# A change to a kernel

A Trainium2 kernel in raw Bass. Each change is traced through the code before it is run; then its result is given, and at the end why.

## The inputs

From the reference program:

~~~python
kernel_name = 'mk_decoder_preln_d1_seqx_r8_90b70a'
~~~

The reference program's inputs, by name, type and shape:

~~~text
x: float32 [8, 56, 128]
ctx_1024: float32 [8, 1500, 128]
L0_attn_W_kv: float32 [128, 32]
L0_attn_g_kv: float32 [32]
L0_attn_W_kdec: float32 [32, 128]
L0_attn_W_vdec: float32 [32, 128]
L0_attn_W_q: float32 [128, 64]
L0_attn_W_qdec: float32 [64, 128]
L0_attn_W_krope: float32 [128, 512]
L0_attn_W_qrope: float32 [64, 512]
L0_attn_W_o: float32 [128, 128]
L0_xattn_projection: float32 [32, 128]
L0_ffn_W_router: float32 [128, 8]
L0_ffn_W_up: float32 [8, 128, 512]
L0_ffn_W_down: float32 [8, 512, 128]
L0_ffn_W_sh_up: float32 [128, 512]
L0_ffn_W_sh_down: float32 [512, 128]
~~~

## The kernel

This version passes the check below. Parts that the changes do not touch are left out, as marked.

~~~python
from contextlib import ExitStack
import concourse.bass as bass
from concourse import mybir
import numpy as np
F32 = mybir.dt.float32
F32R = mybir.dt.float32r
U32 = mybir.dt.uint32
ALU = mybir.AluOpType
ACT = mybir.ActivationFunctionType
AX_X = mybir.AxisListType.X
B, T, D = 8, 56, 128
H, HD, RD = 16, 8, 32
KVR, QR = 32, 64
L, M = 1500, 32
E, HID = 8, 512
LN_EPS, RMS_EPS, XN_EPS, TOPK_EPS = 1e-5, 1e-6, 1e-6, 1e-6
SLOT = 64
PAIRS = B // 2
QK = HD + RD
HP = H // 2
VW = HD + 1
NT = B * T
GR = 4
CT = -(-L // 128)
GL = CT * 32
CW = D + 2
RING = 2
CHUNKS = HID // 128
NCH = (E + 1) * CHUNKS
# ... lines 30 to 43 stand in the diff
        def sem(name):
            return stack.enter_context(nc.semaphore(name))
# ... lines 46 to 53 stand in the diff
        wdh, wdl = sb("wdh", [128, NCH, 128], F32R), sb("wdl", [128, NCH, 128], F32R)
        stats = sb("stats", [128, 3, PAIRS, 6])
        mv = sb("mv", [128, 3, PAIRS, 2])
# ... lines 57 to 66 left out
        vv = sb("vv", [128, B, HP, 2 * VW])
        rt = [sb(f"rt{i}", [128, H, RD]) for i in range(2)]
        qtok = sb("qtok", [128, H, SLOT])
# ... lines 70 to 73 left out
        mx = sb("mx", [128, 2, HP])
        pr = sb("pr", [128, HP, 2, SLOT])
        pT = sb("pT", [128, HP, 128])
        rs = sb("rs", [128, H])
        at = sb("at", [128, H, HD])
        atT = sb("atT", [128, 128])
        x1 = sb("x1", [128, PAIRS, 128])
        y2 = sb("y2", [128, 128])
        y2T = sb("y2T", [128, 128])
# ... lines 83 to 90 stand in the diff
        y3 = sb("y3", [128, 128])
        y3T = sb("y3T", [128, PAIRS, 128])
        y3h, y3l = sb("y3h", [128, PAIRS, 128], F32R), sb("y3l", [128, PAIRS, 128], F32R)
        gate = sb("gate", [128, 3, PAIRS, E])
        top = sb("top", [128, PAIRS, 8])
        topi = sb("topi", [128, PAIRS, 8], U32)
        topf = sb("topf", [128, PAIRS, 2])
        tden = sb("tden", [128, 3, PAIRS])
        sel = sb("sel", [128, 5, PAIRS, E])
        RA = stack.enter_context(nc.psum_tensor("RA", [128, 2, 512], F32))
        RB = stack.enter_context(nc.psum_tensor("RB", [128, 2, 512], F32))
        M0 = stack.enter_context(nc.psum_tensor("M0", [128, 512], F32))
        X0 = stack.enter_context(nc.psum_tensor("X0", [128, 512], F32))
        C0 = stack.enter_context(nc.psum_tensor("C0", [128, 512], F32))
# ... lines 105 to 152 stand in the diff
                sp.dma_start(ctxtv[:, b % RING, :, :], ctx_tr[b]).then_inc(s_ct[b % RING], 16)
            def context_n(b):
                if b >= RING:
                    sp.wait_ge(S["cl"], b - RING + 1)
                sp.dma_start(ctxn[:, b % RING, :], ctx_nat[b]).then_inc(s_cn[b % RING], 16)
            def weights(k):
                if k >= 2:
                    sp.wait_ge(S["wl"], k - 1)
                src = w_up if k < NPC else w_down
# ... lines 162 to 171 stand in the diff
                context_n(b)
                for _ in range((0, 2, 0, 3, 0, 3, 0, 4)[b]):
# ... lines 174 to 182 stand in the diff
                return a[:, b // 2, (b % 2) * SLOT:(b % 2) * SLOT + SLOT]
            def ctx_scores(b):
                pe.wait_ge(s_ct[b % RING], 16 * (b // RING + 1))
                if b >= 1:
                    pe.wait_ge(S["rf"], b)
                for g in range(GR):
                    mm = pe.matmul(C0[M * g:M * (g + 1), 0:GL], col("proj"), ctxtv[:, b % RING, g, :], start=True, stop=True)
                mm.then_inc(S["cs"], 1)
            def ctx_sums(b, half):
                if half == 0:
                    pe.wait_ge(S["rfs"], b + 1)
                    pe.wait_ge(S["cl"], b + 1)
# ... lines 195 to 203 stand in the diff
                if p >= 1:
                    pe.wait_ge(S["smk"], 2 * p)
                for g in range(2):
                    mm = pe.matmul(RA[:, g, 0:8 * QK], qcT[:, p, :], wqc[:, g * 8 * QK:(g + 1) * 8 * QK], start=True, stop=True)
# ... lines 208 to 213 stand in the diff
                for g in range(2):
                    pe.matmul(key_heads(g)[:, :, HD:QK], yT[:, p, :], col("krope")[:, g * 256:(g + 1) * 256], start=True, stop=True)
            def content_keys(p):
                for g in range(2):
                    mm = pe.matmul(key_heads(g)[:, :, 0:HD], kvnT[:, p, :], p32[:, g * 64:(g + 1) * 64], start=True, stop=True)
                mm.then_inc(S["pk"], 1)
            def heads_turned(p):
                pe.wait_ge(S["atn"], p + 1)
                pe.transpose(M0[:, 144:272], at[:, :, :].rearrange("p h d -> p (h d)"), ident).then_inc(S["atp"], 1)
            def attn_out(p):
                pe.wait_ge(S["atT"], p + 1)
                pe.matmul(M0[:, 272:400], atT[:, :], col("wo"), start=True, stop=True).then_inc(S["wo"], 1)
            def y2_transpose(p):
                pe.wait_ge(S["y2"], p + 1)
                if p >= 1:
                    pe.wait_ge(S["y3T"], 2 * p)
                pe.transpose(X0[:, 0:128], y2[:, :], ident).then_inc(S["y2tp"], 1)
            def query_features(p):
                pe.wait_ge(S["y2T"], p + 1)
                pe.matmul(X0[0:M, 128:256], col("proj"), y2T[:, :], start=True, stop=True).then_inc(S["rfqp"], 1)
            def cross_out(p):
                pe.wait_ge(S["rfq"], p + 1)
                pe.wait_ge(S["kvs"], 2 * p + 2)
                for i in range(2):
                    mm = pe.matmul(X0[i * SLOT:(i + 1) * SLOT, 256:256 + D + 1], rfq[:, i * SLOT:(i + 1) * SLOT],
                                   kvs[:, 2 * p + i, :], start=True, stop=True)
                mm.then_inc(S["xo"], 1)
# ... lines 241 to 246 stand in the diff
                pe.wait_ge(S["y1"], p + 1)
                mm = pe.transpose(M0[:, p * 128:(p + 1) * 128], y1[:, p, :], ident)
            mm.then_inc(S["yT"], 1)
            pe.wait_ge(S["qc"], 1)
            for p in range(PAIRS):
                mm = pe.matmul(X0[:, p * KVR:(p + 1) * KVR], yT[:, p, :], col("wkv"), start=True, stop=True)
            mm.then_inc(S["kvtok"], 1)
            pe.matmul(RA[0:QR, 0, :], col("wq"), yT[:, :, :].rearrange("p q t -> p (q t)"), start=True, stop=True).then_inc(S["kvtok"], 1)
            pe.wait_ge(s_inB, 48)
# ... lines 256 to 259 left out
            for p in range(PAIRS):
                mm = pe.transpose(M0[0:KVR, p * 128:(p + 1) * 128], kvn[:, p, :], ident)
            mm.then_inc(S["kvtp"], 1)
            pe.wait_ge(S["kvnT"], 2)
            content_keys(0)
            wv = p32[:, H * HD:2 * H * HD].rearrange("p (j o d) -> p j o d", j=HP, o=2)
            for b in range(B):
                for o in range(2):
# ... lines 268 to 290 stand in the diff
                                      ktok[:, 2 * j:2 * j + 2, :].rearrange("p h d -> p (h d)"), ident)
                mm.then_inc(S["ktp"], 1)
                ctx_scores(2 * p + 1)
                if p >= 2:
                    y3_transpose(p - 2)
                pe.wait_ge(S["qT"], p + 1)
                pe.wait_ge(S["kT"], p + 1)
                for o in range(2):
                    r = slice(64 * o, 64 * o + SLOT)
                    for j in range(HP):
                        for i in range(2):
                            mm = pe.matmul(RA[i * SLOT:(i + 1) * SLOT, o, j * T:(j + 1) * T],
                                           qT[r, j, i * SLOT:(i + 1) * SLOT], kT[r, j, i * SLOT:i * SLOT + T],
                                           start=True, stop=True)
                    mm.then_inc(S["sc"], 1)
                    if o == 0:
# ... lines 307 to 323 stand in the diff
                if p >= 1:
                    pe.wait_ge(S["x1"], p)
                for j in range(HP):
                    for i in range(2):
# ... lines 328 to 367 stand in the diff
                down(c)
                if c + 4 < NCH:
                    up(c + 4)
                if c == 4:
                    pe.wait_ge(S["cmb"], 1)
# ... lines 373 to 391 stand in the diff
                act.wait_ge(S[after], n)
                act.activation(dst, src, ACT.Copy, scale=scale).then_inc(S[done], 1)
            def flat(a):
                return a.rearrange("p a b -> p (a b)")
            def ctx_exp(b):
                act.wait_ge(S["cs"], b + 1)
                if b >= 1:
                    act.wait_ge(S["rft"], b)
                act.activation(rf[:, :], C0[:, 0:GL], ACT.Exp,
                               scale=float(D) ** -0.5).then_inc(S["rf"], 1)
# ... lines 402 to 408 stand in the diff
                act.activation((wuh if k < NPC else wdh)[:, j * PIECE:(j + 1) * PIECE, :], wraw[:, k % 2, :, :],
                               ACT.Copy).then_inc(S["wh"], 1)
            def y3_copies(p):
                copy(y3T[:, p, :], X0[:, 0:128], "y3tp", p + 1, "y3T")
                copy(y3h[:, p, :], X0[:, 0:128], "y3tp", p + 1, "y3T")
            def query_exp(p):
                act.wait_ge(S["rfqp"], p + 1)
                if p >= 1:
                    act.wait_ge(S["xo"], p)
                act.activation(rfq[:, :], X0[0:M, 128:256], ACT.Exp, scale=float(D) ** -0.5).then_inc(S["rfq"], 1)
            ctx_exp(0)
            copy(flat(yT[:, :, :]), M0[:, :], "yT", 1, "qc")
# ... lines 421 to 435 stand in the diff
                if p >= 1:
                    copy(y2T[:, :], X0[:, 0:128], "y2tp", p, "y2T")
                ctx_exp(2 * p + 1)
# ... lines 439 to 460 stand in the diff
            def relu(c):
                act.wait_ge(S["up"], c + 1)
                if c >= 2:
                    act.wait_ge(S["h"], c - 1)
                act.activation(rl[c % 2], ubank[c % 4][:, 0:NT], ACT.Relu).then_inc(S["rl"], 1)
            def hidden_high(c):
                act.wait_ge(S["h"], c + 1)
                if c >= 4:
                    act.wait_ge(S["dn"], c - 3)
                act.activation(hh[:, c % 4, :], hf[:, c % 4, :], ACT.Copy).then_inc(S["hh"], 1)
            relu(0)
            act.wait_ge(S["lg"], 1)
            act.activation(gate[:, 0, :, :], M0[:, 0:PAIRS * E].rearrange("p (q e) -> p q e", q=PAIRS), ACT.Exp,
                           scale=-1.0).then_inc(S["en"], 1)
            for c in range(1, NCH):
                relu(c)
# ... lines 477 to 505 stand in the diff
                j = k % NPC
                low(l[:, j * PIECE:(j + 1) * PIECE, :], wraw[:, k % 2, :, :], h[:, j * PIECE:(j + 1) * PIECE, :], "wl")
            def ln_power(k, p):
# ... lines 509 to 523 left out
            def add_expert(e):
                pool.wait_ge(S["ot"], e)
                if e == 1:
                    pool.wait_ge(S["acc0"], 1)
                else:
                    pool.wait_ge(S["accp"], e - 1)
                pool.tensor_tensor(accv, accv, ot[:, e % 2, :].rearrange("p (b t) -> p b t", b=B),
                                   ALU.add).then_inc(S["accp"], 1)
            for c in range(NCH):
                if on_pool(c):
                    pool.wait_ge(S["hh"], c + 1)
                    if c >= 4:
                        pool.wait_ge(S["dn"], c - 3)
# ... lines 537 to 540 left out
        def _(v):
            count = {}
            def step(ins, name):
                ins.then_inc(S[name], 1)
                count[name] = count.get(name, 0) + 1
            def own(name):
                v.wait_ge(S[name], count[name])
            def bcast(a, shape):
                return a.unsqueeze(len(a.shape)).broadcast_to(shape)
            def high(dst, src):
                return v.tensor_copy(dst, src)
            def low(dst, src, h):
                return v.tensor_tensor(dst, src, h.bitcast(F32), ALU.subtract)
            def ctx_high(b):
# ... lines 555 to 561 stand in the diff
                    own("rfs")
                step(v.transpose(rft[:, :, :].rearrange("p j m -> p (j m)"), rf[:, :]), "rft")
                if b >= 1:
                    v.wait_ge(S["ck"], b)
                own("rft")
                step(high(rfs[:, :, 0, :], rft[:, :, :]), "fh")
                own("fh")
# ... lines 569 to 575 stand in the diff
            def ln_stats(x, k, p):
                step(v.bn_stats(stats[:, k, p, :], x), "ln_stat")
                own("ln_stat")
                step(v.bn_aggr(mv[:, k, p, :], stats[:, k, p, :]), "ln_stat")
            def ln_eps(k, p0, p1):
                own("ln_stat")
# ... lines 582 to 588 stand in the diff
            v.wait_ge(S["ln_pow"], 1)
            for p in range(PAIRS):
                step(ln_apply(y1[:, p, :], xin[:, p, :], 0, p), "y1")
            v.wait_ge(S["kvtok"], 1)
            step(v.tensor_copy(kvt[:, :, :].rearrange("p a b -> p (a b)"), X0[:, 0:PAIRS * KVR]), "kvcp")
            own("kvcp")
            step(v.tensor_tensor(kvsq[:, :, :], kvt[:, :, :], kvt[:, :, :], ALU.mult), "kvsq")
            own("kvsq")
            step(v.tensor_reduce(kvss[:, :], kvsq[:, :, :], AX_X, ALU.add), "kvss")
            own("kvss")
# ... lines 599 to 605 stand in the diff
            def heads(region):
                return region[:, :, 0:8 * QK].rearrange("p g (h d) -> p g h d", h=8)
            def rotate(region, tok, t1, t2, source, done, n):
                src = heads(region)
                th = tok[:, :, :].rearrange("p (g h) d -> p g h d", g=2)
                c4 = [128, 2, 8, RD]
                half = [128, 2, 8, RD // 2]
# ... lines 613 to 621 left out
            def attn_norm(p):
                v.wait_ge(S["pv"], p + 1)
                a = M0[:, 0:HP * 2 * VW].rearrange("p (h d) -> p h d", h=H)
                step(v.reciprocal(rs[:, :], a[:, :, HD]), "rsum")
                own("rsum")
                if p >= 1:
                    v.wait_ge(S["atp"], p)
                step(v.tensor_tensor(at[:, :, :], a[:, :, 0:HD], bcast(rs[:, :], [128, H, HD]), ALU.mult), "atn")
# ... lines 630 to 640 left out
            def residual2(p):
                v.wait_ge(S["xo"], p + 1)
                step(v.tensor_scalar(den[:, 0:1], X0[:, 256 + D:257 + D], XN_EPS * float(M) ** 0.5, None, ALU.add), "den")
                own("den")
                step(v.reciprocal(den[:, 1:2], den[:, 0:1]), "drec")
                own("drec")
                step(v.scalar_tensor_tensor(out=x2[:, p, :], in0=X0[:, 256:256 + D], scalar=den[:, 1:2], in1=x1[:, p, :],
                                            op0=ALU.mult, op1=ALU.add), "x2")
                own("x2")
                ln_stats(x2[:, p, :], 2, p)
                ln_eps(2, p, p + 1)
            def norm3(p):
                v.wait_ge(S["ln_pow"], 2 * p + 3)
# ... lines 654 to 672 stand in the diff
                if p == 0:
                    v.wait_ge(S["v"], 1)
                    for o in range(2):
                        src = M0[64 * o:64 * o + 64, :].rearrange("p (b j d) -> p b j d", b=B, j=HP)
                        ins = v.tensor_copy(vv[64 * o:64 * o + 64, :, :, o * VW:o * VW + HD], src)
                    step(ins, "vv")
# ... lines 679 to 685 left out
                wide = [128, HP, T]
                for o in range(2):
                    v.wait_ge(S["sc"], 2 * p + o + 1)
                    step(v.tensor_tensor(sm[:, o, :, :], RA[:, o, 0:HP * T].rearrange("p (j t) -> p j t", j=HP),
                                         col("mask").unsqueeze(1).broadcast_to(wide), ALU.add), "smk")
                    own("smk")
# ... lines 692 to 697 stand in the diff
                    residual2(p - 1)
                if p >= 2:
                    y3_low(p - 2)
# ... lines 701 to 713 left out
            def hidden(c):
                v.wait_ge(S["rl"], c + 1)
                if c >= 4:
                    v.wait_ge(S["hh"], c - 3)
# ... lines 718 to 720 left out
            def hidden_low(c):
                if on_pool(c):
                    return
                v.wait_ge(S["hh"], c + 1)
                if c >= 4:
                    v.wait_ge(S["dn"], c - 3)
                step(low(hl[:, c % 4, :], hf[:, c % 4, :], hh[:, c % 4, :]), "hlv")
            def tok(a):
                return a.rearrange("p (b t) -> p b t", b=B)
            def expert_out(e):
                v.wait_ge(S["dn"], CHUNKS * (e + 1))
# ... lines 732 to 748 stand in the diff
                own("one")
                step(v.reciprocal(gate[:, 2, :, :], gate[:, 1, :, :]), "prbs")
            def choose_top():
                own("prbs")
                for p in range(PAIRS):
                    step(v.max(top[:, p, :], gate[:, 2, p, :]), "topv")
                own("topv")
                for p in range(PAIRS):
                    step(v.max_index(topi[:, p, :], top[:, p, :], gate[:, 2, p, :]), "topx")
            def choose_share():
                own("topx")
                step(v.tensor_copy(topf[:, :, :], topi[:, :, 0:2]), "topf")
                step(v.tensor_tensor(tden[:, 0, :], top[:, :, 0], top[:, :, 1], ALU.add), "dsum")
                own("dsum")
                step(v.tensor_scalar(tden[:, 1, :], tden[:, 0, :], TOPK_EPS, None, ALU.add), "dsum")
# ... lines 764 to 767 left out
                for k in range(2):
                    step(v.tensor_tensor(sel[:, k, :, :], iota, bcast(topf[:, :, k], shape), ALU.is_equal), "selc")
            def choose_weights():
                own("selc")
                for k in range(2):
                    step(v.tensor_tensor(sel[:, 2 + k, :, :], sel[:, k, :, :], bcast(top[:, :, k], shape), ALU.mult), "selc")
                own("selc")
                step(v.tensor_tensor(sel[:, 0, :, :], sel[:, 2, :, :], sel[:, 3, :, :], ALU.add), "selc")
# ... lines 776 to 801 stand in the diff
    inv_freq = 1.0 / 10000.0 ** (np.arange(0, RD, 2, dtype=np.float32) / RD)
    freqs = np.outer(np.arange(T, dtype=np.float32), inv_freq)
    cos, sin = np.zeros((2, SLOT, RD), np.float32), np.zeros((2, SLOT, RD), np.float32)
    cos[:, :T] = np.cos(np.concatenate([freqs, freqs], -1))
    sin[:, :T] = np.sin(np.concatenate([-freqs, freqs], -1))
    return {
        "ident": np.eye(128, dtype=np.float32), "mask": mask.reshape(128, T), "cos": cos.reshape(128, RD),
        "sin": sin.reshape(128, RD), "iota": np.tile(np.arange(E, dtype=np.float32), (128, 1)),
    }
def kernel(x, ctx_1024, L0_attn_W_kv, L0_attn_g_kv, L0_attn_W_kdec, L0_attn_W_vdec, L0_attn_W_q, L0_attn_W_qdec,
# ... lines 812 to 823 left out
    pack128 = np.concatenate([parts[k] for k in W128], 1)
    wqcat = np.concatenate([a["L0_attn_W_qdec"].reshape(QR, H, HD), a["L0_attn_W_qrope"].reshape(QR, H, RD)], 2)
    pack32 = np.concatenate([a["L0_attn_W_kdec"], a["L0_attn_W_vdec"], a["L0_attn_g_kv"].reshape(KVR, 1)], 1)
# ... lines 827 to 829 left out
    ctx_nat = c.reshape(B, GR, CT, 32, CW).transpose(0, 1, 3, 2, 4).reshape(B, 128, CT * CW)
    ctx_tr = c[:, :, :D].transpose(0, 2, 1).reshape(B, D, GR, GL)
    up = np.concatenate([a["L0_ffn_W_sh_up"][None], a["L0_ffn_W_up"]], 0).reshape(E + 1, D, CHUNKS, 128)
    down = np.concatenate([a["L0_ffn_W_sh_down"][None], a["L0_ffn_W_down"]], 0).reshape(NCH, 128, D)
    arrays = {
        "pack128": pack128, "wqcat": wqcat.reshape(QR, H * QK), "pack32": pack32, "ctx_nat": ctx_nat, "ctx_tr": ctx_tr,
        "w_up": up.transpose(1, 0, 2, 3).reshape(D, NCH, 128), "w_down": down.transpose(1, 0, 2),
    }
    arrays = {k: np.ascontiguousarray(v) for k, v in arrays.items()}
# ... lines 839 to 844 stand in the diff
~~~

## The check

Each version is built for the chip and then run in the instruction-level simulator with its race detector on. The run must end, and the outputs must be finite and agree with the reference within bounds. A version can fail by a data race, a semaphore race, a deadlock, NaN or inf, wrong values, a read of memory that it has not written, or a refusal by the build. The simulator fills memory that was never written with NaN and refuses most reads of bytes that still belong to an earlier tile.

## Change 1, to the kernel above

~~~diff
--- before.py
+++ after.py
@@ -30,14 +30,16 @@
 PIECE = 6
 NPC = NCH // PIECE
 PPP = 2 * NPC // PAIRS
+WARM = 3
 NEG = -3.0e38
 W128 = dict(ident=128, xpad=PAIRS * 128, wkv=KVR, wq=QR, proj=M, krope=H * RD, wo=D, router=E, mask=T, cos=RD, sin=RD, iota=E)
 COL = {}
 for _k, _n in W128.items():
     COL[_k] = (sum(v for v in list(W128.values())[:len(COL)]), _n)
-N_A = sum(W128[k] for k in ("ident", "xpad", "wkv", "wq", "proj"))
+N_X = sum(W128[k] for k in ("ident", "xpad"))
+N_A = N_X + sum(W128[k] for k in ("wkv", "wq", "proj"))
 N_W = sum(W128.values())
-def decoder_layer(nc, pack128, wqcat, pack32, ctx_nat, ctx_tr, w_up, w_down, out):
+def decoder_layer(nc, pack128, wqcat, pack32, ctx_nat, ctx_tr, w_up, w_down, share, out):
     with ExitStack() as stack:
         def sb(name, shape, dt=F32):
             return stack.enter_context(nc.sbuf_tensor(name, shape, dt))
@@ -46,8 +48,7 @@
         pk = sb("pk", [128, N_W])
         wqc = sb("wqc", [QR, H * QK])
         p32 = sb("p32", [KVR, 2 * H * HD + 1])
-        ctxh = sb("ctxh", [128, 2 * CT * CW], F32R)
-        ctxl = sb("ctxl", [128, 2 * CT * CW], F32R)
+        ctxs = sb("ctxs", [128, 2 * CT * 2 * CW], F32R)
         craw = sb("craw", [128, RING * (GR * GL + CT * CW)])
         wraw = sb("wraw", [128, 2, PIECE, 128])
         wuh, wul = sb("wuh", [128, NCH, 128], F32R), sb("wul", [128, NCH, 128], F32R)
@@ -83,8 +84,9 @@
         rfq = sb("rfq", [M, 128])
         rf = sb("rf", [128, GL])
         rft = sb("rft", [128, CT, M])
-        rfsm = sb("rfsm", [128, 1024], F32R)
-        kvl = sb("kvl", [M, D + 1])
+        rfs = sb("rfs", [128, CT, 2, M], F32R)
+        kvl = sb("kvl", [M, 2 * CW])
+        kvh = sb("kvh", [M, 2 * CW])
         kvs = sb("kvs", [M, B, D + 1])
         den = sb("den", [128, 2])
         x2 = sb("x2", [128, PAIRS, 128])
@@ -105,48 +107,48 @@
         K0 = stack.enter_context(nc.psum_tensor("K0", [128, 512], F32))
         cb = craw[:, 0:E * NT].rearrange("p (e t) -> p e t", e=E)
         hf = craw[:, E * NT:(E + 4) * NT].rearrange("p (k t) -> p k t", k=4)
-        hh = ctxh[:, 0:4 * NT].rearrange("p (k t) -> p k t", k=4)
-        hl = ctxl[:, 0:4 * NT].rearrange("p (k t) -> p k t", k=4)
+        hh, hl = (ctxs[:, k * 4 * NT:(k + 1) * 4 * NT].rearrange("p (k t) -> p k t", k=4) for k in range(2))
         rl = [a[:, :, :].rearrange("p h d -> p (h d)")[:, 0:NT] for a in rt]
         ot = qT[:, :, :].rearrange("p j t -> p (j t)")[:, 0:2 * NT].rearrange("p (k t) -> p k t", k=2)
         cT = kT[0:E, 0:4, :]
         acc = kT[:, 4:8, :].rearrange("p q (i t) -> p (q i) t", i=2)
         accv = acc[:, :, 0:T]
         fin = y1
-        cTh, cTl = (rfsm[0:E, k * 512:(k + 1) * 512].rearrange("p (q t) -> p q t", q=PAIRS) for k in range(2))
-        rows = ctxh[0:E, 4 * NT:4 * NT + E * 128].rearrange("p (e t) -> p e t", e=E)
         kvt, kvsq, kvn = (x1[:, k, :].rearrange("p (q d) -> p q d", q=PAIRS) for k in range(3))
-        rfs = rfsm[:, 0:CT * 2 * M].rearrange("p (j k m) -> p j k m", j=CT, k=2)
         ctxn = craw[:, RING * GR * GL:].rearrange("p (r d) -> p r d", r=RING)
         ctxtv = craw[:, 0:RING * GR * GL].rearrange("p (r g t) -> p r g t", r=RING, g=GR)
-        ctxhv, ctxlv = (a[:, :].rearrange("p (r j d) -> p r j d", r=2, j=CT) for a in (ctxh, ctxl))
+        ctxsv = ctxs[:, :].rearrange("p (r j k d) -> p r j k d", r=2, j=CT, k=2)
         ubank = [RA[:, 0, :], RA[:, 1, :], RB[:, 0, :], RB[:, 1, :]]
         obank = [C0[:, :], K0[:, :]]
-        rbank = [M0[:, :], X0[:, :]]
+        fbank = [a[:, 0:256].rearrange("p (q d) -> p q d", q=2) for a in (X0, M0)]
         def on_pool(c):
             return c % 8 in (1, 3, 7)
         def low_count(c):
             return sum(on_pool(k) == on_pool(c) for k in range(c + 1))
         def wait_low(engine, c):
             engine.wait_ge(S["hlp"] if on_pool(c) else S["hlv"], low_count(c))
+        def tiles(b):
+            return ctxn[:, b % RING, :].rearrange("p (j d) -> p j d", j=CT)
         def col(name):
             a, n = COL[name]
             return pk[:, a:a + n]
         ident = col("ident")
         xin = col("xpad").rearrange("p (q d) -> p q d", q=PAIRS)
-        s_inA, s_inB, s_out = sem("s_inA"), sem("s_inB"), sem("s_out")
+        s_x, s_inA, s_inB, s_out = sem("s_x"), sem("s_inA"), sem("s_inB"), sem("s_out")
+        s_share, s_cb = sem("s_share"), sem("s_cb")
         s_cn = [sem(f"s_cn{i}") for i in range(RING)]
         s_ct = [sem(f"s_ct{i}") for i in range(RING)]
         s_w = [sem("s_w0"), sem("s_w1")]
         names = """pads ln_eps ln_stat ln_pow y1 yT qc kvtok kvcp kvsq kvss kvms kvpow kvn kvtp kvnT v vv
             pq pk rq rk qadd kadd qtp ktp qT kT sc smk smx sub prb ptp pT pv rsum atn atp atT wo x1 y2 y2tp y2T
-            rfqp rfq xo den drec x2 y3 y3tp y3T y3l cs rf rft fh rfs ch cl ck kvl kvs wh wl rows lg en one prbs topv topx topf dsum drc selc cmb
-            cmtp cT cts cbp cb up rl h hh hlv hlp dn ot acc0 accd accp ftp fin""".split()
+            rfqp rfq xo den drec x2 y3 y3tp y3T y3l cs rf rft fh rfs ch cl ck kvl kvh kvs wh wl lg en one prbs topv topx topf dsum drc selc cmb
+            cmtp cT up rl h hh hlv hlp dn ot acc0 accd accp ftp fin""".split()
         S = {n: sem("s_" + n) for n in names}
         block = stack.enter_context(nc.Block())
         @block.sync
         def _(sp):
-            sp.dma_start(pk[:, 0:N_A], pack128[:, 0:N_A]).then_inc(s_inA, 16)
+            sp.dma_start(pk[:, 0:N_X], pack128[:, 0:N_X]).then_inc(s_x, 16)
+            sp.dma_start(pk[:, N_X:N_A], pack128[:, N_X:N_A]).then_inc(s_inA, 16)
             def context_t(b):
                 if b >= RING:
                     sp.wait_ge(S["cs"], b - RING + 1)
@@ -162,10 +164,10 @@
                 j = k % NPC
                 sp.dma_start(wraw[:, k % 2, :, :], src[:, j * PIECE:(j + 1) * PIECE, :]).then_inc(s_w[k % 2], 16)
             context_t(0)
-            context_n(0)
             sp.dma_start(pk[:, N_A:N_W], pack128[:, N_A:N_W]).then_inc(s_inB, 16)
             sp.dma_start(wqc[:, :], wqcat).then_inc(s_inB, 16)
             sp.dma_start(p32[:, :], pack32).then_inc(s_inB, 16)
+            context_n(0)
             k = 0
             for b in range(1, B):
                 context_t(b)
@@ -174,9 +176,15 @@
                     weights(k)
                     k += 1
             assert k == 2 * NPC
-            sp.wait_ge(S["fin"], 2)
-            sp.dma_start(out, fin[:, :, :]).then_inc(s_out, 16)
-            sp.wait_ge(s_out, 16)
+            sp.wait_ge(S["cT"], 1)
+            sp.dma_start(share, cT[:, :, :].rearrange("p q (i t) -> p (q i) t", i=2)[:, :, 0:T]).then_inc(s_share, 16)
+            sp.wait_ge(s_share, 16)
+            for e in range(E):
+                sp.dma_start(cb[:, e, :], share[e:e + 1, :, :].rearrange("e b t -> e (b t)").broadcast_to([128, NT])).then_inc(s_cb, 16)
+            for k in range(2):
+                sp.wait_ge(S["fin"], k + 1)
+                sp.dma_start(out[:, 2 * k:2 * k + 2, :], fin[:, 2 * k:2 * k + 2, :]).then_inc(s_out, 16)
+            sp.wait_ge(s_out, 32)
         @block.tensor
         def _(pe):
             def slots(a, b):
@@ -195,9 +203,8 @@
                     if b >= 1:
                         pe.wait_ge(S["kvs"], b)
                 for j in range(half * CT // 2, (half + 1) * CT // 2):
-                    two = rfs[:, j, :, :].rearrange("p k m -> p (k m)")
-                    pe.matmul(K0[0:2 * M, 0:CW], two, ctxhv[:, b % 2, j, :], start=(j == 0), stop=False)
-                    mm = pe.matmul(K0[0:2 * M, 0:CW], two, ctxlv[:, b % 2, j, :], start=False, stop=(j == CT - 1))
+                    mm = pe.matmul(K0[0:2 * M, 0:2 * CW], rfs[:, j, :, :].rearrange("p k m -> p (k m)"),
+                                   ctxsv[:, b % 2, j, :, :].rearrange("p k d -> p (k d)"), start=(j == 0), stop=(j == CT - 1))
                 if half == 1:
                     mm.then_inc(S["ck"], 1)
             def queries(p):
@@ -208,6 +215,13 @@
                 mm.then_inc(S["pq"], 1)
             def key_heads(g):
                 return RB[:, g, 0:8 * QK].rearrange("p (h d) -> p h d", h=8)
+            def queries_turned(p):
+                pe.wait_ge(S["qadd"], p + 1)
+                pe.wait_ge(S["rq"], 3 * (p + 1))
+                for j in range(HP):
+                    mm = pe.transpose(RA[:, j // 4, (j % 4) * 128:(j % 4 + 1) * 128],
+                                      qtok[:, 2 * j:2 * j + 2, :].rearrange("p h d -> p (h d)"), ident)
+                mm.then_inc(S["qtp"], 1)
             def rope_keys(p):
                 if p >= 1:
                     pe.wait_ge(S["pT"], p)
@@ -241,6 +255,10 @@
             def y3_transpose(p):
                 pe.wait_ge(S["y3"], p + 1)
                 pe.transpose(X0[:, 0:128], y3[:, :], ident).then_inc(S["y3tp"], 1)
+            pe.wait_ge(S["pads"], 1)
+            for _ in range(WARM):
+                pe.matmul(K0[:, :], vv[:, 0:2, :, :].rearrange("p b j d -> p (b j d)")[:, 0:128],
+                          vv[:, :, :, :].rearrange("p b j d -> p (b j d)")[:, 0:512], start=True, stop=True)
             pe.wait_ge(s_inA, 16)
             ctx_scores(0)
             for p in range(PAIRS):
@@ -268,23 +286,8 @@
                     mm = pe.matmul(M0[64 * o:64 * o + 64, b * 64:(b + 1) * 64], slots(kvnT, b), wv[:, :, o, :],
                                    start=True, stop=True)
             mm.then_inc(S["v"], 1)
-            for p in range(PAIRS):
-                if p >= 1:
-                    queries(p)
-                    rope_keys(p)
-                    content_keys(p)
-                if p >= 1:
-                    ctx_scores(2 * p)
-                    heads_turned(p - 1)
-                    attn_out(p - 1)
-                pe.wait_ge(S["qadd"], p + 1)
-                pe.wait_ge(S["rq"], 3 * (p + 1))
-                for j in range(HP):
-                    mm = pe.transpose(RA[:, j // 4, (j % 4) * 128:(j % 4 + 1) * 128],
-                                      qtok[:, 2 * j:2 * j + 2, :].rearrange("p h d -> p (h d)"), ident)
-                mm.then_inc(S["qtp"], 1)
-                if p >= 1:
-                    ctx_sums(2 * p - 1, 1)
+            queries_turned(0)
+            for p in range(PAIRS):
                 pe.wait_ge(S["kadd"], p + 1)
                 for j in range(HP):
                     mm = pe.transpose(RB[:, j // 4, (j % 4) * 128:(j % 4 + 1) * 128],
@@ -307,17 +310,20 @@
                         ctx_sums(2 * p, 0)
                 if p >= 1:
                     y2_transpose(p - 1)
-                if p >= 1:
                     query_features(p - 1)
                 ctx_sums(2 * p, 1)
                 if p >= 1:
                     cross_out(p - 1)
+                if p < PAIRS - 1:
+                    queries(p + 1)
                 pe.wait_ge(S["prb"], 2 * (p + 1))
                 for j in range(HP):
                     mm = pe.transpose(RB[:, j // 4, (j % 4) * 128:(j % 4 + 1) * 128],
                                       pr[:, j, :, :].rearrange("p o t -> p (o t)"), ident)
                 mm.then_inc(S["ptp"], 1)
                 ctx_sums(2 * p + 1, 0)
+                if p < PAIRS - 1:
+                    queries_turned(p + 1)
                 pe.wait_ge(S["pT"], p + 1)
                 if p == 0:
                     pe.wait_ge(S["vv"], 1)
@@ -328,40 +334,48 @@
                         mm = pe.matmul(M0[i * SLOT:(i + 1) * SLOT, j * 2 * VW:(j + 1) * 2 * VW],
                                        pT[:, j, i * SLOT:(i + 1) * SLOT], vv[:, 2 * p + i, j, :], start=True, stop=True)
                 mm.then_inc(S["pv"], 1)
+                if p < PAIRS - 1:
+                    rope_keys(p + 1)
+                    content_keys(p + 1)
+                    ctx_scores(2 * p + 2)
+                else:
+                    y3_transpose(p - 1)
+                heads_turned(p)
+                ctx_sums(2 * p + 1, 1)
+                attn_out(p)
             p = PAIRS - 1
-            y3_transpose(p - 1)
-            heads_turned(p)
-            attn_out(p)
-            ctx_sums(2 * p + 1, 1)
             y2_transpose(p)
             query_features(p)
             cross_out(p)
             y3_transpose(p)
             def tokens(a):
                 return a.rearrange("p q (i t) -> p (q i) t", i=2)[:, :, 0:T]
-            def product(bank, wh, wl, xh, xl, first, last):
+            def product_high(bank, wh, wl, xh, first):
                 pe.matmul(bank[:, 0:NT], wh, xh, start=first, stop=False)
-                pe.matmul(bank[:, 0:NT], wh, xl, start=False, stop=False)
-                return pe.matmul(bank[:, 0:NT], wl, xh, start=False, stop=last)
+                pe.matmul(bank[:, 0:NT], wl, xh, start=False, stop=False)
+            def product_low(bank, wh, xl, last):
+                return pe.matmul(bank[:, 0:NT], wh, xl, start=False, stop=last)
             def up(c):
                 if c >= 4:
                     pe.wait_ge(S["h"], c - 3)
-                product(ubank[c % 4], wuh[:, c, :], wul[:, c, :], tokens(y3h[:, :, :]), tokens(y3l[:, :, :]),
-                        True, True).then_inc(S["up"], 1)
+                product_high(ubank[c % 4], wuh[:, c, :], wul[:, c, :], tokens(y3h[:, :, :]), True)
+                if c == 0:
+                    pe.wait_ge(S["y3l"], PAIRS)
+                product_low(ubank[c % 4], wuh[:, c, :], tokens(y3l[:, :, :]), True).then_inc(S["up"], 1)
             def down(c):
                 e, j = divmod(c, CHUNKS)
                 if j == 0 and e >= 2:
                     pe.wait_ge(S["acc0"], 1) if e == 2 else pe.wait_ge(S["ot"], e - 2)
                 pe.wait_ge(S["hh"], c + 1)
+                product_high(obank[e % 2], wdh[:, c, :], wdl[:, c, :], hh[:, c % 4, :], j == 0)
                 wait_low(pe, c)
-                product(obank[e % 2], wdh[:, c, :], wdl[:, c, :], hh[:, c % 4, :], hl[:, c % 4, :],
-                        j == 0, j == CHUNKS - 1).then_inc(S["dn"], 1)
-            pe.wait_ge(S["wl"], 2 * NPC)
-            pe.wait_ge(S["y3l"], PAIRS)
-            up(0)
+                product_low(obank[e % 2], wdh[:, c, :], hl[:, c % 4, :], j == CHUNKS - 1).then_inc(S["dn"], 1)
+            pe.wait_ge(S["y3T"], 2 * PAIRS)
             for p in range(PAIRS):
                 mm = pe.matmul(M0[:, p * E:(p + 1) * E], y3T[:, p, :], col("router"), start=True, stop=True)
             mm.then_inc(S["lg"], 1)
+            pe.wait_ge(S["wl"], 2 * NPC)
+            up(0)
             for c in range(1, 4):
                 up(c)
             for c in range(NCH):
@@ -373,19 +387,10 @@
                     for p in range(PAIRS):
                         mm = pe.transpose(X0[0:E, p * 128:(p + 1) * 128], sel[:, 4, p, :], ident)
                     mm.then_inc(S["cmtp"], 1)
-                if 6 <= c < 6 + E:
-                    e = c - 6
-                    if e == 0:
-                        pe.wait_ge(S["cts"], 2)
-                        pe.wait_ge(S["rows"], 1)
-                    if e >= 2:
-                        pe.wait_ge(S["cb"], e - 1)
-                    pe.matmul(rbank[e % 2][:, 0:NT], rows[:, e, :], tokens(cTh[:, :, :]), start=True, stop=False)
-                    pe.matmul(rbank[e % 2][:, 0:NT], rows[:, e, :], tokens(cTl[:, :, :]), start=False, stop=True).then_inc(S["cbp"], 1)
-            pe.wait_ge(S["accd"], 1)
-            for p in range(PAIRS):
-                mm = pe.transpose(X0[:, p * 128:(p + 1) * 128], acc[:, 2 * p:2 * p + 2, :].rearrange("p b t -> p (b t)"), ident)
-            mm.then_inc(S["ftp"], 1)
+            for p in range(PAIRS):
+                pe.wait_ge(S["accd"], p // 2 + 1)
+                mm = pe.transpose(fbank[p // 2][:, p % 2, :], acc[:, 2 * p:2 * p + 2, :].rearrange("p b t -> p (b t)"), ident)
+                mm.then_inc(S["ftp"], 1)
         @block.scalar
         def _(act):
             def copy(dst, src, after, n, done, scale=1.0):
@@ -402,7 +407,7 @@
             def ctx_low(b):
                 if b >= 1:
                     act.wait_ge(S["kvs"], b)
-                copy(kvl[:, :], K0[M:2 * M, 0:D + 1], "ck", b + 1, "kvl")
+                copy(kvl[:, :], K0[M:2 * M, 0:2 * CW], "ck", b + 1, "kvl")
             def weights_high(k):
                 act.wait_ge(s_w[k % 2], 16 * (k // 2 + 1))
                 j = k % NPC
@@ -421,15 +426,14 @@
             copy(flat(qcT[:, :, :]), RA[0:QR, 0, :], "kvtok", 2, "kvnT")
             act.wait_ge(s_inB, 48)
             copy(flat(kvnT[:, :, :]), M0[0:KVR, :], "kvtp", 1, "kvnT", scale=p32[:, 256:257])
-            for p in range(PAIRS):
-                if p >= 1:
-                    ctx_exp(2 * p)
-                    copy(atT[:, :], M0[:, 144:272], "atp", p, "atT")
+            def turned_queries(p):
                 if p >= 1:
                     act.wait_ge(S["sc"], 2 * p)
                 copy(flat(qT[:, :, :]), flat(RA[:, :, :]), "qtp", p + 1, "qT")
-                if p >= 1:
-                    ctx_low(2 * p - 1)
+            turned_queries(0)
+            for p in range(PAIRS):
+                if p >= 1:
+                    act.wait_ge(S["sc"], 2 * p)
                 copy(flat(kT[:, :, :]), flat(RB[:, :, :]), "ktp", p + 1, "kT")
                 if p >= 2:
                     y3_copies(p - 2)
@@ -439,22 +443,26 @@
                 if p >= 1:
                     query_exp(p - 1)
                 weights_high(PPP * p)
-                act.wait_ge(S["pads"], 1)
+                act.wait_ge(S["pads"], 2)
                 if p >= 1:
                     act.wait_ge(S["ptp"], p)
                 for o in range(2):
                     act.wait_ge(S["sub"], 2 * p + o + 1)
                     act.activation(pr[:, :, o, 0:T], sm[:, o, :, :], ACT.Exp, scale=float(QK) ** -0.5).then_inc(S["prb"], 1)
                 ctx_low(2 * p)
-                weights_high(PPP * p + 1)
                 if p >= 1:
                     act.wait_ge(S["pv"], p)
                 copy(flat(pT[:, :, :]), flat(RB[:, :, :]), "ptp", p + 1, "pT")
+                if p < PAIRS - 1:
+                    turned_queries(p + 1)
+                    ctx_exp(2 * p + 2)
+                else:
+                    y3_copies(p - 1)
+                copy(atT[:, :], M0[:, 144:272], "atp", p + 1, "atT")
+                weights_high(PPP * p + 1)
+                ctx_low(2 * p + 1)
                 weights_high(PPP * p + 2)
             p = PAIRS - 1
-            y3_copies(p - 1)
-            copy(atT[:, :], M0[:, 144:272], "atp", p + 1, "atT")
-            ctx_low(2 * p + 1)
             copy(y2T[:, :], X0[:, 0:128], "y2tp", p + 1, "y2T")
             query_exp(p)
             y3_copies(p)
@@ -477,29 +485,25 @@
                 hidden_high(c - 1)
                 if c == 7:
                     copy(flat(cT[:, :, :]), X0[0:E, :], "cmtp", 1, "cT")
-                if 9 <= c < 9 + E:
-                    e = c - 9
-                    copy(cb[:, e, :], rbank[e % 2][:, 0:NT], "cbp", e + 1, "cb")
             hidden_high(NCH - 1)
         @block.gpsimd
         def _(pool):
             pool.memset(mhalf[:, :], -0.5)
-            pool.memset(vv[:, :, :, :], 0.0)
+            pool.memset(vv[:, :, :, :], 0.0).then_inc(S["pads"], 1)
             pool.memset(qtok[:, :, QK:SLOT], 0.0)
             pool.memset(ktok[:, :, QK:SLOT], 0.0)
             pool.memset(pr[:, :, :, T:SLOT], 0.0).then_inc(S["pads"], 1)
             def power(dst, src, after, n, done):
                 pool.wait_ge(S[after], n)
                 pool.tensor_tensor(dst, src, mhalf[:, 0:src.shape[1]], ALU.pow).then_inc(S[done], 1)
-            pool.wait_ge(S["pads"], 1)
+            pool.wait_ge(S["pads"], 2)
             power(rstd[:, 0, :], vpe[:, 0, :], "ln_eps", 1, "ln_pow")
             power(kvrs[:, :], kvms[:, :], "kvms", 1, "kvpow")
             def low(dst, src, high, done):
                 pool.tensor_tensor(dst, src, high.bitcast(F32), ALU.subtract).then_inc(S[done], 1)
             def ctx_lows(b):
                 pool.wait_ge(S["ch"], b + 1)
-                d = slice((b % 2) * CT * CW, (b % 2 + 1) * CT * CW)
-                low(ctxl[:, d], ctxn[:, b % RING, :], ctxh[:, d], "cl")
+                low(ctxsv[:, b % 2, :, 1, :], tiles(b), ctxsv[:, b % 2, :, 0, :], "cl")
             def weights_low(k):
                 pool.wait_ge(S["wh"], k + 1)
                 h, l = (wuh, wul) if k < NPC else (wdh, wdl)
@@ -555,7 +559,7 @@
                 v.wait_ge(s_cn[b % RING], 16 * (b // RING + 1))
                 if b >= 2:
                     v.wait_ge(S["ck"], b - 1)
-                step(high(ctxh[:, (b % 2) * CT * CW:(b % 2 + 1) * CT * CW], ctxn[:, b % RING, :]), "ch")
+                step(high(ctxsv[:, b % 2, :, 0, :], tiles(b)), "ch")
             def features_split(b):
                 v.wait_ge(S["rf"], b + 1)
                 if b >= 1:
@@ -569,7 +573,9 @@
                 step(low(rfs[:, :, 1, :], rft[:, :, :], rfs[:, :, 0, :]), "rfs")
             def ctx_total(b):
                 v.wait_ge(S["kvl"], b + 1)
-                step(v.tensor_tensor(kvs[:, b, :], K0[0:M, 0:D + 1], kvl[:, :], ALU.add), "kvs")
+                step(v.tensor_tensor(kvh[:, :], K0[0:M, 0:2 * CW], kvl[:, :], ALU.add), "kvh")
+                own("kvh")
+                step(v.tensor_tensor(kvs[:, b, :], kvh[:, 0:D + 1], kvh[:, CW:CW + D + 1], ALU.add), "kvs")
             def y3_low(p):
                 v.wait_ge(S["y3T"], 2 * p + 2)
                 step(low(y3l[:, p, :], y3T[:, p, :], y3h[:, p, :]), "y3l")
@@ -582,7 +588,7 @@
                 step(v.tensor_scalar(vpe[:, k, p0:p1], mv[:, k, p0:p1, 1], LN_EPS, None, ALU.add), "ln_eps")
             def ln_apply(dst, x, k, p):
                 return v.tensor_scalar(dst, x, mv[:, k, p, 0:1], rstd[:, k, p:p + 1], ALU.subtract, ALU.mult)
-            v.wait_ge(s_inA, 16)
+            v.wait_ge(s_x, 16)
             for p in range(PAIRS):
                 ln_stats(xin[:, p, :], 0, p)
             ln_eps(0, 0, PAIRS)
@@ -599,7 +605,7 @@
             step(v.tensor_scalar(kvms[:, :], kvss[:, :], 1.0 / KVR, RMS_EPS, ALU.mult, ALU.add), "kvms")
             v.wait_ge(S["kvpow"], 1)
             step(v.tensor_tensor(kvn[:, :, :], kvt[:, :, :], bcast(kvrs[:, :], [128, PAIRS, KVR]), ALU.mult), "kvn")
-            v.wait_ge(S["pads"], 1)
+            v.wait_ge(S["pads"], 2)
             v.memset(vv[0:64, :, :, HD:HD + 1], 1.0)
             v.memset(vv[64:128, :, :, VW + HD:VW + HD + 1], 1.0)
             ctx_high(0)
@@ -654,19 +660,26 @@
                 if p >= 1:
                     v.wait_ge(S["y3tp"], p)
                 step(ln_apply(y3[:, :], x2[:, p, :], 2, p), "y3")
-            v.wait_ge(s_inB, 48)
-            for p in range(PAIRS):
-                if p >= 1:
-                    attn_norm(p - 1)
-                    v.wait_ge(S["ktp"], p)
+            def turn_queries(p):
+                if p >= 1:
+                    v.wait_ge(S["qtp"], p)
                     own("kadd")
                 rotate(RA, qtok, rt[0], rt[1], "pq", "rq", p + 1)
                 own("rq")
                 step(v.tensor_tensor(qtok[:, :, HD:QK], rt[0][:, :, :], rt[1][:, :, :], ALU.add), "qadd")
+            def turn_keys(p):
                 own("qadd")
+                if p >= 1:
+                    v.wait_ge(S["ktp"], p)
                 rotate(RB, ktok, rt[0], rt[1], "pk", "rk", p + 1)
                 own("rk")
                 step(v.tensor_tensor(ktok[:, :, HD:QK], rt[0][:, :, :], rt[1][:, :, :], ALU.add), "kadd")
+            v.wait_ge(s_inB, 48)
+            turn_queries(0)
+            for p in range(PAIRS):
+                if p >= 1:
+                    attn_norm(p - 1)
+                turn_keys(p)
                 if p >= 1:
                     ctx_total(2 * p - 1)
                 features_split(2 * p)
@@ -692,6 +705,8 @@
                     step(v.tensor_reduce(mx[:, o, :], sm[:, o, :, :], AX_X, ALU.max), "smx")
                     own("smx")
                     step(v.tensor_tensor(sm[:, o, :, :], sm[:, o, :, :], bcast(mx[:, o, :], wide), ALU.subtract), "sub")
+                if p < PAIRS - 1:
+                    turn_queries(p + 1)
                 features_split(2 * p + 1)
                 ctx_total(2 * p)
                 if p >= 1:
@@ -732,17 +747,21 @@
                 if e == 0:
                     step(v.tensor_copy(accv, tok(obank[0][:, 0:NT])), "acc0")
                     return
-                v.wait_ge(S["cb"], e)
+                v.wait_ge(s_cb, 16 * E)
                 if e >= 3:
                     v.wait_ge(S["accp"], e - 2)
-                step(v.tensor_tensor(ot[:, e % 2, :], obank[e % 2][:, 0:NT], cb[:, e - 1, :], ALU.mult), "ot")
-                if e == E:
+                if e < E:
+                    step(v.tensor_tensor(ot[:, e % 2, :], obank[e % 2][:, 0:NT], cb[:, e - 1, :], ALU.mult), "ot")
+                    return
+                v.wait_ge(S["accp"], E - 1)
+                for k in range(2):
+                    t = slice(k * NT // 2, (k + 1) * NT // 2)
+                    half = accv[:, k * B // 2:(k + 1) * B // 2, :]
+                    step(v.tensor_tensor(ot[:, e % 2, t], obank[e % 2][:, t], cb[:, e - 1, t], ALU.mult), "ot")
                     own("ot")
-                    v.wait_ge(S["accp"], E - 1)
-                    step(v.tensor_tensor(accv, accv, tok(ot[:, e % 2, :]), ALU.add), "accd")
+                    step(v.tensor_tensor(half, half, ot[:, e % 2, t].rearrange("p (b t) -> p b t", b=B // 2), ALU.add), "accd")
             shape = [128, PAIRS, E]
             def choose_probs():
-                v.tensor_copy(rows[:, :, :], ident[0:E, 0:E].unsqueeze(2).broadcast_to([E, E, 128])).then_inc(S["rows"], 1)
                 v.memset(acc[:, :, T:SLOT], 0.0)
                 v.wait_ge(S["en"], 1)
                 step(v.tensor_scalar(gate[:, 1, :, :], gate[:, 0, :, :], 1.0, None, ALU.add), "one")
@@ -776,26 +795,20 @@
                 own("selc")
                 own("drc")
                 step(v.tensor_tensor(sel[:, 4, :, :], sel[:, 0, :, :], bcast(tden[:, 2, :], shape), ALU.mult), "cmb")
-            def experts_split():
-                v.wait_ge(S["cT"], 1)
-                step(high(cTh[:, :, :], cT[:, :, :]), "cts")
-                own("cts")
-                step(low(cTl[:, :, :], cT[:, :, :], cTh[:, :, :]), "cts")
             for c in range(NCH):
                 hidden(c)
                 if c >= 1:
                     hidden_low(c - 1)
                 if 2 <= c <= 5:
                     (choose_probs, choose_top, choose_share, choose_weights)[c - 2]()
-                if c == 8:
-                    experts_split()
                 if c % CHUNKS == CHUNKS - 1 and c > CHUNKS:
                     expert_out(c // CHUNKS - 1)
             hidden_low(NCH - 1)
             expert_out(E)
-            v.wait_ge(S["ftp"], 1)
-            step(v.tensor_tensor(fin[:, 0:2, :], X0[:, 0:256].rearrange("p (q d) -> p q d", q=2), x2[:, 0:2, :], ALU.add), "fin")
-            step(v.tensor_tensor(fin[:, 2:4, :], X0[:, 256:512].rearrange("p (q d) -> p q d", q=2), x2[:, 2:4, :], ALU.add), "fin")
+            for k in range(2):
+                v.wait_ge(S["ftp"], 2 * k + 2)
+                step(v.tensor_tensor(fin[:, 2 * k:2 * k + 2, :], fbank[k],
+                                     x2[:, 2 * k:2 * k + 2, :], ALU.add), "fin")
 def _constants():
     mask = np.zeros((2, SLOT, T), np.float32)
     mask[:, :T] = np.where(np.tril(np.ones((T, T), bool)), 0.0, NEG)
@@ -839,6 +852,7 @@
     nc = _bacc.Bacc("TRN2", target_bir_lowering=False, num_devices=1)
     args = [nc.dram_tensor(k, v.shape, mybir.dt.from_np(v.dtype), kind="ExternalInput").ap() for k, v in arrays.items()]
     out = nc.dram_tensor("out", (128, PAIRS, D), F32, kind="ExternalOutput").ap()
-    decoder_layer(nc, *args, out)
+    share = nc.dram_tensor("share", (E, B, T), F32, kind="Internal").ap()
+    decoder_layer(nc, *args, share, out)
     got = _run(nc, [arrays], core_ids=[0]).results[0]["out"]
     return got.reshape(2, SLOT, PAIRS, D).transpose(2, 0, 1, 3)[:, :, :T].reshape(B, T, D)
~~~

### Trace

1. Hunks in order.
- Constants: `WARM`; `N_X` = 128+512 = 640; `share` argument.
- SBUF: `ctxh`/`ctxl` become `ctxs` [128, 6240]; `rfsm` becomes `rfs`; `kvl` widens to 260; `kvh` is new.
- Views: `hh`, `hl` move into `ctxs`; `rows`, `cTh`, `cTl`, `rbank` go; `fbank` on X0/M0.
- Semaphores: `s_x`, `s_share`, `s_cb`, `kvh` arrive; `rows`, `cts`, `cbp`, `cb` go.
- SP: split first load, `context_n(0)` later, `share` round trip, output in halves.
- PE: one 260-wide sum matmul per tile; `queries_turned`; warm matmuls on K0; a rotated loop; split products; `ftp` per pair.
- ACT: `turned_queries`, `ctx_exp`, `atT`, `ctx_low` and one `weights_high` move.
- Pool: `pads` counts to 2. DVE: `turn_queries`/`turn_keys`, `ctx_total`, halved last expert, no `experts_split`.
- Host: DRAM tensor `share` (8, 8, 56).

2. Loads. `ident` and `xpad` arrive under `s_x`. DVE waits `s_x` before `xin`. PE's first `ident` use follows `S["y1"]`, which DVE raises after `s_x`. PE still waits `s_inA` before `proj`. Each read has its load ahead of it.

3. Warm matmuls. Is `vv` written, and is DVE's later memset ordered after these reads? PE waits `pads` 1, attached to the `vv` memset. The operands are [128,128] and [128,512], the output one full bank. DVE writes ones to `vv` only after `v.wait_ge(S["kvtok"], 1)`, raised by a later PE matmul; the Trainium skill (TensorE page) has MATMULs complete in program order. `kvtok` closes it. Users of the other pads wait for 2.

4. Context sums. CT = 12, CW = 130. The moving operand is 2·130 = 260 contiguous columns, 1040 bytes of a 2 KiB bank. Rows 0–31 hold high features times (hi|lo), rows 32–63 low features times the same. `kvh` adds the row groups, and `kvs` adds columns 0:129 and 130:259, so all four products are summed. RAW on `kvh` has `own("kvh")`. Reuse of K0 waits `kvs`; ACT's `ctx_low(b)` waits `kvs` b, so `kvl` and (through `kvl`) `kvh` are free too. `ctx_high(b)` waits `ck` b-1, `ctx_lows` waits `ch`; even and odd slots stay apart. SBUF change is -1024+524+1040 = +540 bytes per partition, small.

5. Rotated loop, RA. At trip p: scores, DVE `smk` 2p+2, then `queries(p+1)`, whose own line waits `smk` 2(p+1). DVE `turn_queries(p+1)` waits `qtp` p+1 and `own("kadd")`, protecting `qtok` and `rt`. `queries_turned(p+1)` waits `qadd` p+2 and `rq` 3(p+2). ACT's copy waits `sc` 2(p+1) for the old `qT`, and the next scores wait `qT` p+2. For p=0 these are `smk` 2, `qtp` 1, `qadd` 2, `sc` 2; at p=3 all are skipped by `p < PAIRS - 1`. The bank always changes owner across a wait.

6. RB, M0, C0, X0. `rope_keys(p+1)` waits `pT` p+1. `turn_keys` has `own("qadd")` and `ktp` p. `heads_turned(p)` waits `atn` p+1, after DVE's M0 reads; `attn_out` waits `atT`; the next `pv` waits `x1`. `ctx_scores(2p+2)` waits `rf` 2p+2. At p=3 `y3_transpose(2)` overwrites X0[:,0:128] after `query_features(2)` waited `y2T` 3, and `y2_transpose(3)` waits `y3T` 6.

7. Can the printed queues lock? Trip 0: PE reaches `queries(1)` after `ctx_sums(0,1)`; DVE passes `sub`, then `turn_queries(1)` gets `pq` 2. ACT's exponentials and `ctx_low(0)` give `prb` and `kvl`; DVE's `features_split(1)` and `ctx_total(0)` give `rfs` 2 and `kvs` 1, so `ctx_sums(1,0)` and `queries_turned(1)` run. ACT copies `pT`, then `qT`; PE does `pv`, keys, `ctx_scores(2)`, and waits `atn` 1. DVE enters trip 1 with `attn_norm(0)`, which needs only `pv` 1. Then `atp`, `atT`, `ck` 2 and `kvl` 2 follow. Trip 2 is alike with `kvs` 5 and `pq` 4. In trip 3 `y3_transpose(2)` still precedes `heads_turned(3)`, and ACT's `y3_copies(2)` still precedes the `atT` copy.

8. Weights. `weights_high(3p+1)` now follows the `atT` copy, so `wh` comes later. SP: w2–w4 sit after context 3, w5–w7 after context 5. w7 needs `wl` 6, from `weights_high(5)` at the end of trip 1, before `context_t(6)` is needed at the end of trip 2; w8 needs `wl` 7, from `weights_high(6)`, early in trip 2. These resolve. On Pool, would a `weights_low(3p+1)` ahead of `ln_power(2, p-1)` close a cycle through `norm3`, `attn_norm` and `atT`? Pool's loop and the call place of `norm3` are left out, so this stays undecided.

9. Expert tail, shares. `cT` viewed as (q i) t and cut to T is [8,8,56], matching `share`. SP waits `cT` 1, writes, waits `s_share` 16, then issues eight broadcast reads into `cb`, 448 elements each. DVE waits 16·8 = 128, the full count of all eight; the Trainium skill's DMA page says only the full increment means data landed. `cb` (0:3584 of `craw`) overlies context buffers whose last readers precede `cT` through `cl` and PE order. `expert_out(1)` runs at c=11, `cT` at c=7, so no cycle.

10. Removed waits. `cts`, `rows`, `cbp` and `cb` go together with their producers and consumers. `up(0)` reads `y3h` after `y3T` 8 and `y3l` after `y3l` 4; later `up` calls inherit both. `wl` 12 stands before `up(0)`. In `down`, `hh` is waited before the high parts and `wait_low` before `hl`; `hh` (0:1792) and `hl` (1792:3584) fit 6240, and first writes come after every `ctx_sums`.

11. Last expert. `ot` reaches 7, then 8 and 9; PE needs at most 6. `accp` 7 is waited before the halves, which cover tokens 0:224 and 224:448 and batches 0:4 and 4:8. Each add follows `own("ot")`. PE transposes pairs 0,1 after `accd` 1 into X0, pairs 2,3 after `accd` 2 into M0; DVE reads X0 at `ftp` 2 and M0 at `ftp` 4. PE fills M0 while DVE reads X0, different banks. Output halves wait `fin` 1 and 2, final `s_out` 32.

12. Weighing. No printed line yields a race, unwritten read or wrong sum. The riskiest new access is the broadcast read of `share`, closed by `sp.wait_ge(s_share, 16)` and DVE's `16 * E`. The remaining doubt is a deadlock through the unseen Pool order against the moved `weights_high`. The forecast is a pass.

Verdict before the run: it passes the check (chance of passing: 77 in 100).

### Result

The version passed the check.

## Why change 1 passed

A near version failed with a data race:

~~~text
PsumBankConflict: PSUM bank conflict (core 0): PE WRITE(X0) and the earlier DVE READ(X0) both use PSUM bank 5, partitions 0-31, and nothing orders them: the earlier instruction is DVE instruction #286 and engine PE is only synchronized with DVE instructions through #285.
Prior Instruction I-2287 : DVE TensorTensor wait:S[s_ftp]>=2 out=[dt.float32@y1_set:[[512, 128], [1, 256]]] in=[dt.float32@X0_set:[[512, 128], [1, 256]], dt.float32@x2_set:[[512, 128], [1, 256]]] op=AluOpType.add  update:S[s_fin]++1
[cut]
~~~

From that version to this one:

~~~diff
--- before.py
+++ after.py
@@ -121,4 +121,5 @@
         ubank = [RA[:, 0, :], RA[:, 1, :], RB[:, 0, :], RB[:, 1, :]]
         obank = [C0[:, :], K0[:, :]]
+        fbank = [a[:, 0:256].rearrange("p (q d) -> p q d", q=2) for a in (X0, M0)]
         def on_pool(c):
             return c % 8 in (1, 3, 7)
@@ -389,5 +390,5 @@
             for p in range(PAIRS):
                 pe.wait_ge(S["accd"], p // 2 + 1)
-                mm = pe.transpose(X0[:, p * 128:(p + 1) * 128], acc[:, 2 * p:2 * p + 2, :].rearrange("p b t -> p (b t)"), ident)
+                mm = pe.transpose(fbank[p // 2][:, p % 2, :], acc[:, 2 * p:2 * p + 2, :].rearrange("p b t -> p (b t)"), ident)
                 mm.then_inc(S["ftp"], 1)
         @block.scalar
@@ -807,5 +808,5 @@
             for k in range(2):
                 v.wait_ge(S["ftp"], 2 * k + 2)
-                step(v.tensor_tensor(fin[:, 2 * k:2 * k + 2, :], X0[:, 256 * k:256 * (k + 1)].rearrange("p (q d) -> p q d", q=2),
+                step(v.tensor_tensor(fin[:, 2 * k:2 * k + 2, :], fbank[k],
                                      x2[:, 2 * k:2 * k + 2, :], ALU.add), "fin")
 def _constants():
~~~

The tail is where this version could most easily have broken. PE transposes pairs 0 and 1 after `accd` 1, and DVE adds that half into `fin` at `ftp` 2. Meanwhile PE goes on to pairs 2 and 3 after `accd` 2. DVE raises `accd` 2 before it starts the first `fin` add, so that wait orders PE's later transposes after nothing in the add.

In the near version all four transposes went to X0. The message shows DVE's `fin` add, waiting `S[s_ftp]>=2` and reading 256 columns of X0, against a later PE write to X0: bank 5, partitions 0-31, PE synchronized with DVE only through #285 while the read is #286. The columns differ, but the bank is the same. The PSUM page gives the rule: two engines on one bank and quadrant collide, disjoint columns included, so a wait must guard the bank.

This version defines `fbank = [... for a in (X0, M0)]` and writes `fbank[p // 2][:, p % 2, :]`. The second half lands in M0 while DVE reads X0, and DVE reads M0 only at `ftp` 4, after PE's last write. No added wait is needed; the separate bank replaces it.

On a chip. No chip run of this version is shown, and a pass in the simulator leaves that open.

The trace in hindsight. The forecast was right. Step 11 decided it: "PE fills M0 while DVE reads X0, different banks" is the fact that separates this version from the near one. Step 8 left a possible cycle through Pool open because `ln_power` and the call place of `norm3` are left out; the result settles that the run ends. Step 12 ranked the `share` broadcast as the riskiest access, closed by `sp.wait_ge(s_share, 16)`; the near run shows the X0/M0 tail was the place that had actually broken.

To carry over. When a PSUM result is split so that VectorE reads one half while TensorE writes the next, check that the halves lie in different banks or quadrants, or that a wait orders the write after the read; disjoint columns of one bank and quadrant do not suffice.
